# A change to a kernel

A Trainium2 kernel in raw Bass. Each change is traced through the code before it is run; then its result is given, and at the end why.

## The kernel

This version passes the check below. Parts that the changes do not touch are left out, as marked.

~~~python
import math
from contextlib import ExitStack
import concourse.bass as bass
from concourse import mybir
F32 = mybir.dt.float32
I32 = mybir.dt.int32
BF16 = mybir.dt.bfloat16
ALU = mybir.AluOpType
ACT = mybir.ActivationFunctionType
AX = mybir.AxisListType.X
P = 128
BANK = 512
LN_EPS = 1e-5
BN_EPS = 1e-5
GT = 8
GE = GT * P
CLS = 8
NZB = 4
ZT = 4
NZS = 4
NY = 26
NOH = 15
LNT = 14
HEAD = 512
HC = 4
HB = 8
NRING = 8
HEAD_ENDS = (209, 296, 362, 418, 467, HEAD)
HEAD_NODES = (5, 6, 7, 8, 9, 9)
SUM_NODES = 256
HALF = 32
NABS = 8
NHOH = 4
REL_STEP = 1
WIN_BLOCK = 12
WINS = (64, 72, 80, 88, 96, 108, 116, 124, 134, 142, 152)
WIN = max(WINS)
DONE_GROUP, DONE_NODES, DONE_STEP = 176, 9216, 5
REGS = 32
SP_EVERY, SP_FIRST, NSP = 50, 58, 3
ACT_BATCH, ACT_REST, ACT_EPI, ACT_TILES, NACT = 13, 64, 10, 9, 2
def rgcn_kernel(nc, x, src, dst, etype, weight, basis, comp, bias, res_w, res_b, gamma, beta, out):
    N, F = x.shape
    E = src.shape[0]
    R = comp.shape[0]
    NT = math.ceil(N / P)
    LAST = N - (NT - 1) * P
    NQ = NT // 2
    NCH = math.ceil(NT * P / BANK)
    NCLS = R // CLS
    NG = math.ceil(E / GE)
    LE = E - (NG - 1) * GE
    NTILES = math.ceil(E / P)
    HG = HEAD // GT
    NGZ = NG - HG
    GA, GB = math.ceil(NGZ / 2), NGZ // 2
    EH = HEAD * P
    HR = HEAD // HC
    NHB = HEAD // HB
    NHK = len(HEAD_ENDS)
    NZT = NTILES - HEAD
    NLN = NT // LNT
    assert NLN + 2 == F // CLS + 1 and NT % 2 == 0 and NT % LNT == 0 and CLS * F == BANK and F == 64 and R == 2 * HALF
    assert 64 < GB <= GA <= P and HEAD % GT == 0 and HEAD % HB == 0 and HR <= P and len(WINS) * WIN_BLOCK == NGZ
    units = [(g, range(GT)) for g in range(NGZ - 1)] + [(NGZ - 1, range(NZT - (NGZ - 1) * GT))]
    seq = [(HEAD + g * GT + i, u, k, len(tiles)) for u, (g, tiles) in enumerate(units) for k, i in enumerate(tiles)]
    assert len(seq) == NZT
    unit_end = [n for n, (_, _, k, size) in enumerate(seq) if k == size - 1]
    act_tile_at = []
    for a in range(ACT_TILES):
        rows = (a + 1) * P
        if rows <= ACT_BATCH * NHB:
            act_tile_at.append(rows * (NZT * 0.82) / (ACT_BATCH * NHB) + 40)
        else:
            act_tile_at.append(NZT * 0.82 + (rows - ACT_BATCH * NHB) * 0.36 + 40)
    owner, queue_at, nsp, nact = {}, 0, 0, 0
    for u, (_, tiles) in enumerate(units):
        queue_at += len(tiles)
        if u >= len(units) - 2:
            continue
        if nact < ACT_TILES and queue_at >= act_tile_at[nact]:
            owner[unit_end[u]] = ("act", nact)
# ... lines 83 to 88 left out
    pool_tiles = [t for t in range(NZT) if t not in owner]
    pool_nth = {t: q for q, t in enumerate(pool_tiles)}
    def window(u):
        return WINS[u // WIN_BLOCK]
    chunk_of = [sum(t >= end for end in HEAD_ENDS) for t in range(HEAD)]
    chunk_from = (0,) + HEAD_ENDS[:-1]
    METAS = ["key", "lo", "hi", ("idx", 0), ("rel", 0), ("wgt", 0), ("idx", 1), ("rel", 1), ("wgt", 1), "hstats", "zstats"]
    METAS_AT = 4
    HKEYS_AT, ZROWS_AT = 2, 3
    EPI = 2 * BANK
    NEPI = math.ceil(NT * P / EPI)
    EPI_EARLY = DONE_NODES // EPI
    epi_width = [min(BANK, NT * P // 2 - n * BANK) for n in range(NEPI)]
    done_unit = DONE_GROUP - HG - 1
    epi_after = [unit_end[done_unit] + (n + 1) * DONE_STEP for n in range(EPI_EARLY)]
    assert DONE_NODES % EPI == 0 and epi_after[-1] + NOH + 1 < NZT
    DUMP = NT * P
    ROWS = DUMP + P
# ... lines 107 to 115 left out
    HEAD_FROM, HEAD_UNTIL = 4, unit_end[done_unit] - 2 * NOH
# ... lines 117 to 124 left out
    table = nc.dram_tensor("z_table", [NCLS * N * CLS, F], F32)
    accd = nc.dram_tensor("acc_rows", [ROWS, F], F32)
    hd = nc.dram_tensor("head_rows", [NHB, P, HB * F], F32)
    wd = nc.dram_tensor("w_full", [P, HALF * F], F32)
    with ExitStack() as ctx:
        def sb(name, shape, dt=F32):
            return ctx.enter_context(nc.sbuf_tensor(name, shape, dt))
        def sem(name):
            return ctx.enter_context(nc.semaphore(name))
        ARENA = NT * P + SUM_NODES + 16
        NCLEAR, NSC = math.ceil(ARENA / 2048), SUM_NODES * HALF // 2048
        acc = sb("acc", [P, ARENA])
# ... lines 137 to 139 left out
        dst_i, src_i, ety_i = (zr_i[:, k] for k in range(3))
        rel_f, idx_f, wgt_f = zr_f[:, 0], zr_f[:, 1], zr_f[:, 3]
# ... lines 142 to 148 left out
        def rest(size):
            free[0] += size
            assert free[0] <= NCH * BANK
            return rflat[:, free[0] - size:free[0]]
# ... lines 153 to 155 left out
        ab = rest(NABS * 2 * F).rearrange("p (s a f) -> p s a f", s=NABS, f=F)
# ... lines 157 to 167 left out
        oh = shared[:, NY * F:NY * F + NOH * WIN].rearrange("p (s n) -> p s n", n=WIN)
# ... lines 169 to 188 left out
        off_i = sb("off_i", [1, HEAD], I32)
        chunk_i = sb("chunk_i", [1, NHK], I32)
        chunk_f = sb("chunk_f", [1, NHK])
        over = sb("over", [1, 2 * NHK + len(WINS)])
        hm = sb("hm", [P, 2, 3, HB])
        hw = sb("hw", [P, 2, HB, 2])
        ident = sb("ident", [P, P])
        stack2 = sb("stack2", [P, F])
# ... lines 197 to 201 left out
        compT = sb("compT", [R, R])
        resw_sb = sb("resw_sb", [F, 2 * F])
        cols = sb("cols", [P, 4])
        gstat = sb("gstat", [P, 2, 3])
        base_i = sb("base_i", [1, NGZ], I32)
        flag_f = sb("flag_f", [1, 2])
        flag_i = sb("flag_i", [1, 1], I32)
        bst = sb("bst", [P, NEPI, 6])
# ... lines 210 to 218 left out
        gyn = sb("gyn", [P, F])
        gsum = sb("gsum", [P, F])
        zps = ctx.enter_context(nc.psum_tensor("zps", [P, NZB, BANK], F32))
        aps = ctx.enter_context(nc.psum_tensor("aps", [P, 2, BANK], F32))
        mps = ctx.enter_context(nc.psum_tensor("mps", [P, 2, BANK], F32))
        mflat = mps[:, :, :].rearrange("p b n -> p (b n)")
        s_x = [sem(f"s_x{c}") for c in range(NLN)]
# ... lines 226 to 231 left out
        s_pz, s_ez, s_ed = sem("s_pz"), sem("s_ez"), sem("s_ed")
# ... lines 233 to 240 left out
        s_met, s_mt, s_me = sem("s_met"), sem("s_mt"), sem("s_me")
# ... lines 242 to 245 left out
        s_oh, s_agg, s_acc = sem("s_oh"), sem("s_agg"), sem("s_acc")
# ... lines 247 to 249 left out
        s_hoh, s_hagg, s_hadd, s_rel, s_flush, s_hout = (
            sem(n) for n in ("s_hoh", "s_hagg", "s_hadd", "s_rel", "s_flush", "s_hout"))
# ... lines 252 to 255 left out
        s_e1, s_eh, s_ey, s_bst, s_st, s_sc, s_o, s_oc, s_out = (
            sem(n) for n in ("s_e1", "s_eh", "s_ey", "s_bst", "s_st", "s_sc", "s_o", "s_oc", "s_out"))
        s_cols = sem("s_cols")
        AHEAD = 2
# ... lines 260 to 266 left out
        emptied = {s_ez: 0, s_ed: 0}
# ... lines 268 to 287 left out
        def bank_of(job):
            return zps[:, at[job] % NZB, :]
        NST = NCLS // ZT
        STORES = [(t, h) for t in range(NT) for h in range(NST)]
        zview = table[:, :].rearrange("(n r) f -> n (r f)", r=R)
        def head_due(n):
            return max(0, min(NHB, int((62 + 3.05 * n - 34) / (1.28 * HB))))
        def evac_done_of_store(n):
            return 1 + ZT * (n + 1)
        def table_landed(e):
            for k in range(NZS):
                e.wait_ge(s_zst[k], 16 * len(range(k, len(STORES), NZS)))
        def head_stored(e):
            for k in range(NRING):
                e.wait_ge(s_hst[k], 16 * len(range(k, NHB, NRING)))
        def fast_path_flag(e):
            e.wait_ge(s_flag, 1)
            return e.value_load(flag_i[0:1, 0:1], min_val=0, max_val=1)
        def fetch(e, regs, t, r, to, landed):
            u = seq[t][1]
            ch, g = divmod(u, GA)
            if r % REGS == 0:
                e.load(regs, last_rows[g:g + 1, ch, r:r + REGS])
            at_row = e.snap(regs[r % REGS], min_val=0, max_val=NCLS * N * CLS - 1)
            e.dma_start(to[r:r + 1, :], table[bass.ds(at_row, 1), :]).then_inc(landed, 16)
        block = ctx.enter_context(nc.Block())
        @block.sync
        def _(e):
            xv = x[0:(NT - 1) * P, :].rearrange("(t p) f -> p t f", p=P)
# ... lines 317 to 322 left out
            for arr, to in ((dst, dst_i), (src, src_i), (etype, ety_i), (weight, wgt_f)):
                g1 = EH + GA * GE
                e.dma_start(to[0:GA, 0, :], arr[EH:g1].rearrange("(g n) -> g n", n=GE)).then_inc(s_zin, 16)
                e.dma_start(to[0:64, 1, :], arr[g1:g1 + 64 * GE].rearrange("(g n) -> g n", n=GE)).then_inc(s_zin, 16)
                e.dma_start(to[64:GB - 1, 1, :], arr[g1 + 64 * GE:(NG - 1) * GE].rearrange("(g n) -> g n", n=GE)).then_inc(s_zin, 16)
                e.dma_start(to[GB - 1:GB, 1, 0:LE], arr[E - LE:E].rearrange("(g n) -> g n", n=LE)).then_inc(s_zin, 16)
                if arr is not weight:
                    e.dma_start(to[GB - 1:GB, 1, LE:GE], arr[E - (GE - LE):E].rearrange("(g n) -> g n", n=GE - LE)).then_inc(s_zin, 16)
            def store_head(b):
                e.wait_ge(s_hg[b % NRING], 16 * HB * (b // NRING + 1))
                e.dma_start(hd[b, :, :], ring[:, b % NRING, :, :].rearrange("p i f -> p (i f)")).then_inc(s_hst[b % NRING], 16)
# ... lines 334 to 396 left out
        def _(e):
            e.memset(ident[:, :], 0.0).then_inc(s_pc, 1)
            e.memset(stack2[:, :], 0.0).then_inc(s_pc, 1)
            e.memset(lower[:, :], 0.0).then_inc(s_pc, 1)
            e.memset(ones[:, :], 1.0)
            e.wait_ge(s_pc, 3)
            e.affine_select(out=ident[:, :], in_=ident[:, :], compare_op=ALU.not_equal, fill=1.0,
                            base=0, pattern=[[-1, P]], channel_multiplier=1).then_inc(s_cst, 1)
            e.affine_select(out=lower[:, :], in_=lower[:, :], compare_op=ALU.is_ge, fill=1.0,
                            base=0, pattern=[[1, P]], channel_multiplier=-1).then_inc(s_cst, 1)
            e.affine_select(out=stack2[:, :], in_=stack2[:, :], compare_op=ALU.not_equal, fill=1.0,
                            base=0, pattern=[[-1, F]], channel_multiplier=1).then_inc(s_pc, 1)
            e.wait_ge(s_pc, 4)
            e.affine_select(out=stack2[:, :], in_=stack2[:, :], compare_op=ALU.not_equal, fill=1.0,
                            base=-F, pattern=[[-1, F]], channel_multiplier=1).then_inc(s_cst, 1)
            e.iota(iota[:, :], [[1, max(HEAD_NODES) * HALF]], base=0, channel_multiplier=0,
                   allow_small_or_imprecise_dtypes=True).then_inc(s_cst, 1)
            e.iota(dumprow[:, :], [[1, 1]], base=DUMP, channel_multiplier=1,
                   allow_small_or_imprecise_dtypes=True).then_inc(s_cst, 1)
            e.wait_ge(s_hidx, 1)
            for t in range(HEAD):
                b, i = divmod(t, HB)
                if i == 0 and b >= NRING:
                    e.wait_ge(s_hst[b % NRING], 16 * (b // NRING))
                e.indirect_dma_start(out=ring[:, b % NRING, i, :], out_offset=None, in_=x,
                                     in_offset=bass.IndirectOffsetOnAxis(ap=idx_all[:, t:t + 1], axis=0)
                                     ).then_inc(s_hg[b % NRING], 16)
            flag = fast_path_flag(e)
            table_landed(e)
            with e.If(flag < 1):
                e.wait_ge(s_g["me"], 1)
                e.wait_ge(s_g["clr"], 16 * math.ceil(ROWS // P * F / 2048))
                with e.Fori(0, NTILES) as t:
                    e.tensor_copy(gidx[:, :], idx_all[:, bass.ds(t, 1)]).then_inc(s_g["idx"], 1)
                    e.wait_ge(s_g["idx"], t + 1)
                    e.sem_inc(s_g["go"], 1)
                    e.indirect_dma_start(out=gy[:, :], out_offset=None, in_=table[:, :],
                                         in_offset=bass.IndirectOffsetOnAxis(ap=gidx[:, :], axis=0)).then_inc(s_g["y"], 16)
                    e.wait_ge(s_g["sum"], t + 1)
                    e.sem_inc(s_g["go"], 1)
                    e.indirect_dma_start(out=accd[:, :], out_offset=bass.IndirectOffsetOnAxis(ap=gsidx[:, :], axis=0),
                                         in_=gsum[:, :], in_offset=None, compute_op=ALU.add).then_inc(s_g["add"], 16)
                    e.wait_ge(s_g["add"], t * 16 + 16)
            with e.Else():
                e.wait_ge(s_me, len(METAS))
                for q, t in enumerate(pool_tiles):
                    col = seq[t][0]
                    if q >= NY:
                        e.wait_ge(s_agg, pool_tiles[q - NY] + 1)
                    e.indirect_dma_start(out=ys[:, q % NY, :], out_offset=None, in_=table[:, :],
                                         in_offset=bass.IndirectOffsetOnAxis(ap=idx_all[:, col:col + 1], axis=0)
                                         ).then_inc(s_y[q % NY], 16)
        @block.scalar
        def _(e):
            def head_rows(arr):
                return arr[0:EH].rearrange("(p n) -> p n", p=HR)
# ... lines 453 to 463 left out
            def take(job, to, frm):
                e.wait_ge(s_pz, at[job] + 1)
                e.activation(to, frm, ACT.Copy).then_inc(s_ez, 1)
            def square(c):
                e.wait_ge(s_xc, c + 1)
                if c >= 2:
                    e.wait_ge(s_var, c - 1)
                e.activation(sq[:, c % 2, :, :], xr[:, c * LNT:(c + 1) * LNT, :], ACT.Square).then_inc(s_sq, 1)
            def deviation(c):
                e.wait_ge(s_var, c + 1)
                e.activation(mom[:, 3, c * LNT:(c + 1) * LNT], mom[:, 2, c * LNT:(c + 1) * LNT], ACT.Sqrt).then_inc(s_dev, 1)
# ... lines 475 to 491 left out
            def second_part(c):
                n = X0 + c
                w = min(BANK, NT * P - c * BANK)
                e.wait_ge(s_rem, n + 1)
                e.activation(xp[F:P, c, 0, 0:w], rem[F:P, n % 2, 0:w], ACT.Copy).then_inc(s_p2, 1)
            def products(c):
                for n in range(c * BANK // P * NST, min((c + 1) * BANK // P, NT) * NST):
                    t, h = STORES[n]
                    rows = LAST if t == NT - 1 else P
                    if n == NZS - 1:
                        e.wait_ge(s_wd, 16)
                    if n >= NZS:
                        e.wait_ge(s_zst[n % NZS], 16 * (n // NZS))
                    for i in range(ZT):
                        job = ("z", h * ZT + i, t)
                        take(job, zst[0:rows, n % NZS, i, :], bank_of(job)[0:rows, :])
# ... lines 508 to 525 left out
            for n in range(NEPI):
                w = epi_width[n]
                e.wait_ge(s_pz, at["r", n] + 1)
                e.activation(res[:, n, 0:w], bank_of(("r", n))[:, 0:w], ACT.Relu, bias=cols[:, 1:2]).then_inc(s_ez, 1)
            def shifted(n):
                w = epi_width[n]
                e.wait_ge(s_e1, n + 1)
                e.activation(acc[:, n * EPI:n * EPI + w], zps[:, n % NZB, 0:w], ACT.Relu, bias=cols[:, 0:1]).then_inc(s_eh, 1)
            flag = fast_path_flag(e)
            with e.If(flag >= 1):
                def clear(to):
                    w = to.shape[1]
                    return e.activation(to, ones[:, 0:1].broadcast_to([P, w]), ACT.Copy, scale=0.0)
                head_stored(e)
                e.wait_ge(s_me, len(METAS))
                for a in range(0, ARENA, 2048):
                    clear(acc[:, a:min(a + 2048, ARENA)]).then_inc(s_acc, 1)
                table_landed(e)
                for a in range(0, SUM_NODES * HALF, 2048):
# ... lines 545 to 548 left out
                def fetch_rows(count):
                    for n in range(fetched_rows[0], min(fetched_rows[0] + count, ACT_TILES * P)):
                        a, r = divmod(n, P)
                        if r == 0 and a >= NACT:
                            e.wait_ge(s_agg, tiles_of_queue["act"][a - NACT] + 1)
                        fetch(e, regs, tiles_of_queue["act"][a], r, act_rows[:, a % NACT, :], s_act[a % NACT])
                        fetched_rows[0] = n + 1
# ... lines 556 to 601 left out
        def _(e):
            steps = {s_dv: 0, s_tail: 0, s_g["fix"]: 0}
            def link(ins, s=s_dv):
                steps[s] += 1
                ins.then_inc(s, 1)
                e.wait_ge(s, steps[s])
# ... lines 608 to 611 left out
            def take_head(to_all):
                return e.tensor_copy(to_all[:, 0:HEAD].rearrange("p (g i) -> p i g", i=HC),
                                     mflat[:, 0:HC * P].rearrange("p (i g) -> p i g", i=HC)[:, :, 0:HR])
            def centre(c):
                t0, t1 = c * LNT, (c + 1) * LNT
                e.wait_ge(s_x[c], 32 if c == NLN - 1 else 16)
                link(e.tensor_reduce(mom[:, 0, t0:t1], xr[:, t0:t1, :], AX, ALU.add))
                link(e.tensor_scalar(mom[:, 1, t0:t1], mom[:, 0, t0:t1], 1.0 / F, None, ALU.mult))
                e.tensor_tensor(xr[:, t0:t1, :], xr[:, t0:t1, :],
                                mom[:, 1, t0:t1].unsqueeze(2).broadcast_to([P, LNT, F]), ALU.subtract).then_inc(s_xc, 1)
            def variance(c):
                t0, t1 = c * LNT, (c + 1) * LNT
                e.wait_ge(s_sq, c + 1)
                link(e.tensor_reduce(mom[:, 2, t0:t1], sq[:, c % 2, :, :], AX, ALU.add))
                e.tensor_scalar(mom[:, 2, t0:t1], mom[:, 2, t0:t1], 1.0 / F, LN_EPS, ALU.mult, ALU.add).then_inc(s_var, 1)
            def scale(c):
                t0, t1 = c * LNT, (c + 1) * LNT
                e.wait_ge(s_dev, c + 1)
                e.reciprocal(mom[:, 3, t0:t1], mom[:, 3, t0:t1]).then_inc(s_ln, 1)
            def duplicate(c):
                t0, t1 = c * BANK // P, min((c + 1) * BANK // P, NT)
                e.wait_ge(s_ln, math.ceil(t1 / LNT))
                if c >= 2:
                    e.wait_ge(s_pz, at["x", c - 2] + 1)
                e.tensor_tensor(xdup[:, c % 2, 0:t1 - t0, :, :],
                                xr[:, t0:t1, :].unsqueeze(2).broadcast_to([P, t1 - t0, 2, F]),
                                mom[:, 3, t0:t1].unsqueeze(2).unsqueeze(3).broadcast_to([P, t1 - t0, 2, F]),
                                ALU.mult).then_inc(s_dup, 1)
# ... lines 640 to 669 left out
            def stats_of_head():
                e.tensor_copy(base_h.rearrange("p (g i) -> p i g", i=HC),
                              mps[0:1, 0, 0:HC * P].rearrange("p (i g) -> p i g", i=HC)[:, :, 0:HR])
                e.tensor_copy(span_h.rearrange("p (g i) -> p i g", i=HC),
                              mps[0:1, 1, 0:HC * P].rearrange("p (i g) -> p i g", i=HC)[:, :, 0:HR]).then_inc(s_me, 1)
                link(e.engine_nop())
                for k, (a, b) in enumerate(zip(chunk_from, HEAD_ENDS)):
# ... lines 677 to 683 left out
                e.tensor_copy(chunk_i[:, :], chunk_f[:, :])
                link(e.tensor_copy(off_i[:, :], base_h))
            def stats_of_groups():
                e.tensor_copy(base_i[:, :], mps[0:1, 0, 0:NGZ])
                e.tensor_reduce(flag_f[:, 0:1], mps[0:1, 0, DONE_GROUP - HG:NGZ], AX, ALU.min)
                for k, w in enumerate(WINS):
                    at_k = 2 * NHK + k
                    last = e.tensor_reduce(over[:, at_k:at_k + 1], mps[0:1, 1, k * WIN_BLOCK:(k + 1) * WIN_BLOCK], AX, ALU.max)
                last.then_inc(s_me, 1)
                e.wait_ge(s_me, len(METAS))
                for k, w in enumerate(WINS):
                    at_k = 2 * NHK + k
                    last = e.tensor_scalar(over[:, at_k:at_k + 1], over[:, at_k:at_k + 1], float(w - 1), None, ALU.subtract)
                link(last)
                link(e.tensor_scalar(flag_f[:, 0:1], flag_f[:, 0:1], float(DONE_NODES), None, ALU.is_ge))
                link(e.tensor_reduce(flag_f[:, 1:2], over[:, :], AX, ALU.max))
                e.scalar_tensor_tensor(out=flag_i[:, :], in0=flag_f[:, 1:2], scalar=0.0, in1=flag_f[:, 0:1],
                                       op0=ALU.is_le, op1=ALU.mult).then_inc(s_flag, 1)
            def tiles_of(a):
                return a[0:HR, :].rearrange("p (c n) -> p c n", c=HC)
            def base_of_tiles():
                return hspan[0:HR, 0, :].unsqueeze(2).broadcast_to([HR, HC, P])
            def keys_of_head():
                e.wait_ge(s_hin, 16 * 3)
                e.tensor_reduce(hspan[0:HR, 0, :], tiles_of(hdst_i), AX, ALU.min)
                link(e.tensor_reduce(hspan[0:HR, 1, :], tiles_of(hdst_i), AX, ALU.max))
                link(e.tensor_tensor(hspan[0:HR, 1, :], hspan[0:HR, 1, :], hspan[0:HR, 0, :], ALU.subtract))
                e.tensor_scalar(hmod_i[0:HR, :], hety_i[0:HR, :], HALF - 1, None, ALU.bitwise_and)
                link(e.tensor_tensor(tiles_of(hkey_f), tiles_of(hdst_i), base_of_tiles(), ALU.subtract))
                link(e.scalar_tensor_tensor(out=hkey_f[0:HR, :], in0=hkey_f[0:HR, :], scalar=float(HALF), in1=hmod_i[0:HR, :],
                                            op0=ALU.mult, op1=ALU.add))
                link(e.tensor_scalar(hmask_f[0:HR, :], hety_i[0:HR, :], float(HALF), None, ALU.is_ge))
                link(e.tensor_tensor(hhi_f[0:HR, :], hlo_f[0:HR, :], hmask_f[0:HR, :], ALU.mult))
                e.tensor_tensor(hlo_f[0:HR, :], hlo_f[0:HR, :], hhi_f[0:HR, :], ALU.subtract).then_inc(s_met, 1)
            def rows_of_table(ch, g):
                e.wait_ge(s_zin, 16 * 19)
                e.tensor_reduce(gstat[0:g, ch, 0:1], dst_i[0:g, ch, :], AX, ALU.min)
                e.scalar_tensor_tensor(out=last_rows[0:g, ch, :], in0=src_i[0:g, ch, GE - P:GE], scalar=float(R),
                                       in1=ety_i[0:g, ch, GE - P:GE], op0=ALU.mult, op1=ALU.add)
                link(e.tensor_reduce(gstat[0:g, ch, 1:2], dst_i[0:g, ch, :], AX, ALU.max))
                e.tensor_scalar(rel_f[0:g, ch, :], dst_i[0:g, ch, :], gstat[0:g, ch, 0:1], None, ALU.subtract)
                e.tensor_tensor(gstat[0:g, ch, 2:3], gstat[0:g, ch, 1:2], gstat[0:g, ch, 0:1], ALU.subtract)
                e.scalar_tensor_tensor(out=idx_f[0:g, ch, :], in0=src_i[0:g, ch, :], scalar=float(R),
                                       in1=ety_i[0:g, ch, :], op0=ALU.mult, op1=ALU.add).then_inc(s_met, 1)
            def take_meta(n):
                what = METAS[n]
                e.wait_ge(s_mt, n + 1)
                if what == "hstats":
                    stats_of_head()
                elif what == "zstats":
                    stats_of_groups()
                elif n < 3:
                    take_head({"key": rel_all, "lo": wgt_all, "hi": hi_all}[what]).then_inc(s_me, 1)
                else:
                    to_all = {"idx": idx_all, "rel": rel_all, "wgt": wgt_all}[what[0]]
                    c0, g = HEAD + what[1] * GA * GT, (GA, GB)[what[1]]
                    e.tensor_copy(to_all[:, c0:c0 + g * GT].rearrange("p (g i) -> p i g", i=GT),
                                  mflat.rearrange("p (i g) -> p i g", i=GT)[:, :, 0:g]).then_inc(s_me, 1)
# ... lines 742 to 765 left out
            def moments(n):
                w = epi_width[n]
                y = acc[:, n * EPI:n * EPI + w]
                e.wait_ge(s_eh, n + 1)
                e.tensor_tensor(y, y, res[:, n, 0:w], ALU.add).then_inc(s_ey, 1)
                e.wait_ge(s_ey, n + 1)
                if n < NEPI - 1:
                    e.bn_stats(bst[:, n, :], y).then_inc(s_bst, 1)
                else:
                    e.bn_stats(bst[0:F, n, :], y[0:F, :])
                    e.bn_stats(bst[F:P, n, :], y[F:P, 0:w - (P - LAST)]).then_inc(s_bst, 1)
            flag = fast_path_flag(e)
            with e.If(flag < 1):
# ... lines 779 to 787 left out
                with e.Fori(0, NTILES) as t:
# ... lines 789 to 804 left out
                    e.wait_ge(s_g["y"], t * 16 + 16)
                    e.tensor_scalar(gyn[:, :], gy[:, :], gdst[:, 1:2], None, ALU.mult).then_inc(s_g["tc"], 1)
                    e.wait_ge(s_g["mm"], t + 1)
                    e.tensor_copy(gsum[:, :], mps[:, 1, 0:F]).then_inc(s_g["sum"], 1)
                for q in range(NQ):
                    e.wait_ge(s_g["tp"], q + 1)
                    e.tensor_copy(acc[0:F, 2 * q * P:(2 * q + 1) * P], aps[0:F, q % 2, 0:P])
                    e.tensor_copy(acc[F:P, (2 * q + 1) * P:(2 * q + 2) * P], aps[F:P, q % 2, 0:P]).then_inc(s_g["back"], 1)
                e.engine_nop().then_inc(s_sum, 1)
                for n in range(EPI_EARLY):
                    moments(n)
            with e.Else():
                regs = [[e.alloc_register(f"off{k}_{i}") for i in range(HB)] for k in range(2)]
                added = [0]
                def add_up(u):
                    added[0] += 1
                    base = e.value_load(base_i[0:1, u:u + 1], min_val=0, max_val=N - 1)
                    e.wait_ge(s_agg, unit_end[u] + 1)
                    e.wait_ge(s_acc, u + NCLEAR)
                    win = acc[:, bass.ds(base, window(u))]
                    e.tensor_tensor(win, win, aps[:, u % 2, 0:window(u)], ALU.add).then_inc(s_acc, 1)
                def add_head(t):
                    b, i = divmod(t, HB)
                    w = HEAD_NODES[chunk_of[t]] * HALF
                    off = e.snap(regs[b % 2][i], min_val=0, max_val=SUM_NODES * HALF - w)
                    e.wait_ge(s_hagg, t + 1)
                    e.wait_ge(s_hadd, t)
                    e.wait_ge(s_flush, NSC * (chunk_of[t] + 1))
                    win = sacc[:, bass.ds(off, w)]
                    e.tensor_tensor(win, win, mps[:, t % 2, 0:w], ALU.add).then_inc(s_hadd, 1)
                for kind, t, *_ in sums:
                    if kind == "tile":
                        col, u, k, size = seq[t]
                        w = window(u)
                        if t >= NOH:
                            e.wait_ge(s_agg, t - NOH + 1)
                        e.tensor_scalar(oh[:, t % NOH, 0:w], iota[:, 0:w], rel_all[:, col:col + 1], wgt_all[:, col:col + 1],
                                        ALU.is_equal, ALU.mult).then_inc(s_oh, 1)
                        if k == size - 1 and u >= 1:
                            add_up(u - 1)
                        if t - NOH - 1 in epi_after:
                            moments(epi_after.index(t - NOH - 1))
                    elif kind == "centre":
# ... lines 848 to 853 left out
                        e.tensor_tensor(rows, rows, hm[:, b % 2, 0, :].unsqueeze(2).broadcast_to([P, HB, F]),
                                        ALU.subtract).then_inc(s_hc, 1)
                    elif kind == "spread":
                        e.wait_ge(s_hsq, t + 1)
                        link(e.tensor_reduce(hm[:, t % 2, 1, :], hsq[:, :, :], AX, ALU.add), s_tail)
                        e.tensor_scalar(hm[:, t % 2, 1, :], hm[:, t % 2, 1, :], 1.0 / F, LN_EPS, ALU.mult, ALU.add).then_inc(s_hvar, 1)
                    elif kind == "factor":
                        e.wait_ge(s_hdev, t + 1)
# ... lines 862 to 867 left out
                    elif kind == "head":
                        w = HEAD_NODES[chunk_of[t]] * HALF
                        if t >= NHOH:
                            e.wait_ge(s_hagg, t - NHOH + 1)
                        e.tensor_scalar(hoh[:, t % NHOH, 0:w], iota[:, 0:w], rel_all[:, t:t + 1], None,
                                        ALU.is_equal).then_inc(s_hoh, 1)
                        if t not in chunk_from:
                            add_head(t - 1)
                        if t + 1 in HEAD_ENDS:
                            add_head(t)
                    elif kind == "flush":
                        base = e.value_load(chunk_i[0:1, t:t + 1], min_val=0, max_val=N - 1)
                        e.wait_ge(s_rel, t + 1)
                        e.wait_ge(s_acc, NCLEAR + added[0])
                        win = acc[0:F, bass.ds(base, SUM_NODES)]
                        e.tensor_tensor(win, win, zps[0:F, NZB - 1, 0:SUM_NODES], ALU.add).then_inc(s_hout, 1)
                        e.wait_ge(s_hout, t + 1)
                add_up(len(units) - 1)
                e.wait_ge(s_acc, len(units) + NCLEAR)
                e.engine_nop().then_inc(s_sum, 1)
            for n in range(EPI_EARLY, NEPI):
# ... lines 889 to 919 left out
        def _(e):
            def transpose(to, frm, k):
                return e.matmul(to, lhsT=frm, rhs=ident[0:k, 0:k], is_transpose=True, start=True, stop=True)
            def bank(job):
                if at[job] >= NZB:
                    e.wait_ge(*nth[jobs[at[job] - NZB]])
                return bank_of(job)
            def head_tiles(frm):
                for i in range(HC):
                    last = transpose(mflat[:, i * P:i * P + HR], frm[0:HR, i * P:(i + 1) * P], HR)
                return last
# ... lines 931 to 946 left out
            def transposed_x(c):
                b = bank(("x", c))
                t0, t1 = c * BANK // P, min((c + 1) * BANK // P, NT)
                e.wait_ge(s_dup, c + 1)
                for t in range(t0, t1):
                    last = transpose(b[:, (t - t0) * P:(t - t0 + 1) * P],
                                     xdup[:, c % 2, t - t0, :, :].rearrange("p a f -> p (a f)"), P)
                last.then_inc(s_pz, 1)
            def three_parts(to, stationary, moving):
                for a, (px, pw) in enumerate(((0, 0), (0, 1), (1, 2))):
                    last = e.matmul(to, lhsT=stationary(px, pw), rhs=moving(px, pw), start=(a == 0), stop=(a == 2))
                return last
            def product(c, t):
                b = bank(("z", c, t))
                ch, n0 = divmod(t * P, BANK)
                if c == 0 and n0 == 0:
                    e.wait_ge(s_xo, ch + 1)
                    e.wait_ge(s_p2, X0 + ch + 1)
                three_parts(b, lambda px, pw: xp[:, ch, px, n0:n0 + P],
                            lambda px, pw: wp[:, pw, c * CLS:(c + 1) * CLS, :].rearrange("p r f -> p (r f)")).then_inc(s_pz, 1)
            def residual(c):
                b = bank(("r", c))
                for ch in range(2 * c, min(2 * c + 2, NCH)):
                    tiles = min(BANK, NT * P - ch * BANK) // P
                    for h in range(2):
                        last = three_parts(
                            b[h * F:(h + 1) * F, (ch - 2 * c) * 2 * P:(ch - 2 * c) * 2 * P + tiles // 2 * P],
                            lambda px, pw: wp[:, pw, R, :],
                            lambda px, pw: xp[:, ch, px, 0:tiles * P].rearrange("p (t a n) -> p t a n", a=2, n=P)[:, :, h, :])
                last.then_inc(s_pz, 1)
            def meta(n):
                what = METAS[n]
                if n:
                    e.wait_ge(s_me, n)
                if what == "hstats":
                    for k in range(2):
                        for i in range(HC):
                            last = transpose(mps[0:1, k, i * P:i * P + HR], hspan[0:HR, k, i:i + 1], HR)
                    last.then_inc(s_mt, 1)
                elif what == "zstats":
                    for k, b in ((0, 0), (2, 1)):
                        transpose(mps[0:1, b, 0:GA], gstat[0:GA, 0, k:k + 1], GA)
                        last = transpose(mps[0:1, b, GA:NGZ], gstat[0:GB, 1, k:k + 1], GB)
                    last.then_inc(s_mt, 1)
                elif n < 3:
                    e.wait_ge(s_met, 1)
                    head_tiles({"key": hkey_f, "lo": hlo_f, "hi": hhi_f}[what]).then_inc(s_mt, 1)
                else:
                    frm, ch = {"idx": idx_f, "rel": rel_f, "wgt": wgt_f}[what[0]], what[1]
                    g = (GA, GB)[ch]
                    e.wait_ge(s_met, ch + 2)
                    for i in range(GT):
                        last = transpose(mflat[:, i * P:i * P + g], frm[0:g, ch, i * P:(i + 1) * P], g)
                    last.then_inc(s_mt, 1)
            for c in range(NCH + AHEAD):
                if c < NCH:
# ... lines 1003 to 1011 left out
            def sum_halves(n):
                if n == 0:
                    e.wait_ge(s_ez, emptied[s_ez])
                if n >= NZB:
                    e.wait_ge(s_eh, n - NZB + 1)
                w = epi_width[n]
                both = acc[:, n * EPI:n * EPI + 2 * w].rearrange("p (t a n) -> p t a n", a=2, n=P)
                for h in range(2):
                    last = e.matmul(zps[h * F:(h + 1) * F, n % NZB, 0:w], lhsT=stack2[:, :], rhs=both[:, :, h, :],
                                    start=True, stop=True)
                last.then_inc(s_e1, 1)
            flag = fast_path_flag(e)
            with e.If(flag < 1):
                e.wait_ge(s_g["me"], 1)
                with e.Fori(0, NTILES) as t:
                    e.wait_ge(s_g["bcast"], t + 1)
                    transpose(mps[:, 0, 0:P], gdstb[:, :], P).then_inc(s_g["row"], 1)
                    e.wait_ge(s_g["tc"], t + 1)
                    e.matmul(mps[:, 1, 0:F], lhsT=geq[:, :], rhs=gyn[:, :], start=True, stop=True).then_inc(s_g["mm"], 1)
                e.wait_ge(s_g["back"], 16)
                for q in range(NQ):
                    if q >= 2:
                        e.wait_ge(s_g["back"], 16 + q - 1)
                    transpose(aps[:, q % 2, 0:P], xo[:, 2 * q:2 * q + 2, :].rearrange("p t f -> p (t f)"), P).then_inc(s_g["tp"], 1)
                e.wait_ge(s_sum, 1)
                for n in range(EPI_EARLY):
                    sum_halves(n)
            with e.Else():
                by_relation = sacc.rearrange("p (n r) -> p r n", r=HALF)
                for kind, t, *r in sums:
                    if kind == "tile":
                        _, u, k, size = seq[t]
                        if k == 0 and u >= 2:
                            e.wait_ge(s_acc, u - 1 + NCLEAR)
                        if t in pool_nth:
                            q = pool_nth[t]
                            e.wait_ge(s_y[q % NY], 16 * (q // NY + 1))
                            rows = ys[:, q % NY, :]
                        elif owner[t][0] == "sp":
# ... lines 1051 to 1056 left out
                            rows = act_rows[:, j % NACT, :]
                        e.wait_ge(s_oh, t + 1)
                        h, w = (k % 2) * F, window(u)
                        e.matmul(aps[h:h + F, u % 2, 0:w], lhsT=rows, rhs=oh[:, t % NOH, 0:w],
                                 start=(k < 2), stop=(k >= size - 2)).then_inc(s_agg, 1)
                        if t in epi_after:
                            if t == epi_after[0]:
                                e.wait_ge(s_acc, done_unit + 1 + NCLEAR)
                                e.wait_ge(s_hout, NHK)
                            sum_halves(epi_after.index(t))
                    elif kind == "head":
                        w = HEAD_NODES[chunk_of[t]] * HALF
                        e.wait_ge(s_hab, t + 1)
                        e.wait_ge(s_hoh, t + 1)
                        if t >= 2:
                            e.wait_ge(s_hadd, t - 1)
                        e.matmul(mps[:, t % 2, 0:w], lhsT=ab[:, t % NABS, :, :].rearrange("p a f -> p (a f)"),
                                 rhs=hoh[:, t % NHOH, 0:w], start=True, stop=True).then_inc(s_hagg, 1)
                    elif kind == "relations":
                        if r[0] == 0:
                            e.wait_ge(s_wf, 16)
                            e.wait_ge(s_hadd, HEAD_ENDS[t])
                            if t:
                                e.wait_ge(s_hout, t)
# ... lines 1081 to 1083 left out
                        if r[0] + REL_STEP == HALF:
                            last.then_inc(s_rel, 1)
            e.wait_ge(s_sum, 1)
            for n in range(EPI_EARLY, NEPI):
# ... lines 1088 to 1098 left out
_INS = ["x", "src", "dst", "edge_type_64", "edge_weight1", "L0_gnn_basis", "L0_gnn_comp", "L0_gnn_bias",
        "L0_gnn_res_w", "L0_gnn_res_b", "L0_gnn_gamma", "L0_gnn_beta"]
def kernel(**inputs):
# ... lines 1102 to 1106 left out
    for name in _INS:
# ... lines 1108 to 1111 left out
        args.append(nc.dram_tensor(f"in_{name}", a.shape, mybir.dt.from_np(a.dtype), kind="ExternalInput").ap())
    shape = inputs["x"].shape
    args.append(nc.dram_tensor("out_x", shape, F32, kind="ExternalOutput").ap())
# ... lines 1115 to 1118 left out
~~~

## The check

Each version is built for the chip and then run in the instruction-level simulator with its race detector on. The run must end, and the outputs must be finite and agree with the reference within bounds. A version can fail by a data race, a semaphore race, a deadlock, NaN or inf, wrong values, a read of memory that it has not written, or a refusal by the build. The simulator fills memory that was never written with NaN and refuses most reads of bytes that still belong to an earlier tile.

## Change 1, to the kernel above

~~~diff
--- before.py
+++ after.py
@@ -18,8 +18,11 @@
 NZB = 4
 ZT = 4
 NZS = 4
-NY = 26
-NOH = 15
+NY = 36
+NOH = 20
+UT = 4
+NAP = 4
+LAG = 2
 LNT = 14
 HEAD = 512
 HC = 4
@@ -30,10 +33,11 @@
 SUM_NODES = 256
 HALF = 32
 NABS = 8
-NHOH = 4
+NHOH = 5
+NHP = 4
 REL_STEP = 1
 WIN_BLOCK = 12
-WINS = (64, 72, 80, 88, 96, 108, 116, 124, 134, 142, 152)
+WINS = (36, 40, 46, 50, 54, 60, 64, 68, 72, 76, 82)
 WIN = max(WINS)
 DONE_GROUP, DONE_NODES, DONE_STEP = 176, 9216, 5
 REGS = 32
@@ -62,8 +66,9 @@
     NLN = NT // LNT
     assert NLN + 2 == F // CLS + 1 and NT % 2 == 0 and NT % LNT == 0 and CLS * F == BANK and F == 64 and R == 2 * HALF
     assert 64 < GB <= GA <= P and HEAD % GT == 0 and HEAD % HB == 0 and HR <= P and len(WINS) * WIN_BLOCK == NGZ
-    units = [(g, range(GT)) for g in range(NGZ - 1)] + [(NGZ - 1, range(NZT - (NGZ - 1) * GT))]
-    seq = [(HEAD + g * GT + i, u, k, len(tiles)) for u, (g, tiles) in enumerate(units) for k, i in enumerate(tiles)]
+    NU = GT // UT
+    units = [range(u * UT, min((u + 1) * UT, NZT)) for u in range(math.ceil(NZT / UT))]
+    seq = [(HEAD + t, u, k, len(tiles)) for u, tiles in enumerate(units) for k, t in enumerate(tiles)]
     assert len(seq) == NZT
     unit_end = [n for n, (_, _, k, size) in enumerate(seq) if k == size - 1]
     act_tile_at = []
@@ -74,9 +79,9 @@
         else:
             act_tile_at.append(NZT * 0.82 + (rows - ACT_BATCH * NHB) * 0.36 + 40)
     owner, queue_at, nsp, nact = {}, 0, 0, 0
-    for u, (_, tiles) in enumerate(units):
+    for u, tiles in enumerate(units):
         queue_at += len(tiles)
-        if u >= len(units) - 2:
+        if u >= len(units) - 2 * NU or u % NU < NU - 1:
             continue
         if nact < ACT_TILES and queue_at >= act_tile_at[nact]:
             owner[unit_end[u]] = ("act", nact)
@@ -89,7 +94,7 @@
     pool_tiles = [t for t in range(NZT) if t not in owner]
     pool_nth = {t: q for q, t in enumerate(pool_tiles)}
     def window(u):
-        return WINS[u // WIN_BLOCK]
+        return WINS[u // (WIN_BLOCK * NU)]
     chunk_of = [sum(t >= end for end in HEAD_ENDS) for t in range(HEAD)]
     chunk_from = (0,) + HEAD_ENDS[:-1]
     METAS = ["key", "lo", "hi", ("idx", 0), ("rel", 0), ("wgt", 0), ("idx", 1), ("rel", 1), ("wgt", 1), "hstats", "zstats"]
@@ -99,7 +104,7 @@
     NEPI = math.ceil(NT * P / EPI)
     EPI_EARLY = DONE_NODES // EPI
     epi_width = [min(BANK, NT * P // 2 - n * BANK) for n in range(NEPI)]
-    done_unit = DONE_GROUP - HG - 1
+    done_unit = (DONE_GROUP - HG) * NU - 1
     epi_after = [unit_end[done_unit] + (n + 1) * DONE_STEP for n in range(EPI_EARLY)]
     assert DONE_NODES % EPI == 0 and epi_after[-1] + NOH + 1 < NZT
     DUMP = NT * P
@@ -189,7 +194,7 @@
         off_i = sb("off_i", [1, HEAD], I32)
         chunk_i = sb("chunk_i", [1, NHK], I32)
         chunk_f = sb("chunk_f", [1, NHK])
-        over = sb("over", [1, 2 * NHK + len(WINS)])
+        over = sb("over", [1, 2 * NHK + NU * len(WINS)])
         hm = sb("hm", [P, 2, 3, HB])
         hw = sb("hw", [P, 2, HB, 2])
         ident = sb("ident", [P, P])
@@ -202,8 +207,8 @@
         compT = sb("compT", [R, R])
         resw_sb = sb("resw_sb", [F, 2 * F])
         cols = sb("cols", [P, 4])
-        gstat = sb("gstat", [P, 2, 3])
-        base_i = sb("base_i", [1, NGZ], I32)
+        gstat = sb("gstat", [P, 2, 3, NU])
+        base_i = sb("base_i", [1, NGZ * NU], I32)
         flag_f = sb("flag_f", [1, 2])
         flag_i = sb("flag_i", [1, 1], I32)
         bst = sb("bst", [P, NEPI, 6])
@@ -219,7 +224,7 @@
         gyn = sb("gyn", [P, F])
         gsum = sb("gsum", [P, F])
         zps = ctx.enter_context(nc.psum_tensor("zps", [P, NZB, BANK], F32))
-        aps = ctx.enter_context(nc.psum_tensor("aps", [P, 2, BANK], F32))
+        aps = ctx.enter_context(nc.psum_tensor("aps", [P, NAP, 2 * BANK // NAP], F32))
         mps = ctx.enter_context(nc.psum_tensor("mps", [P, 2, BANK], F32))
         mflat = mps[:, :, :].rearrange("p b n -> p (b n)")
         s_x = [sem(f"s_x{c}") for c in range(NLN)]
@@ -304,12 +309,13 @@
             e.wait_ge(s_flag, 1)
             return e.value_load(flag_i[0:1, 0:1], min_val=0, max_val=1)
         def fetch(e, regs, t, r, to, landed):
-            u = seq[t][1]
-            ch, g = divmod(u, GA)
+            ch, g = divmod(seq[t][1] // NU, GA)
             if r % REGS == 0:
                 e.load(regs, last_rows[g:g + 1, ch, r:r + REGS])
             at_row = e.snap(regs[r % REGS], min_val=0, max_val=NCLS * N * CLS - 1)
             e.dma_start(to[r:r + 1, :], table[bass.ds(at_row, 1), :]).then_inc(landed, 16)
+        def head_psum(t):
+            return (mps[:, 0, :], mps[:, 1, :], zps[:, 0, :], zps[:, 1, :])[t % NHP]
         block = ctx.enter_context(nc.Block())
         @block.sync
         def _(e):
@@ -684,16 +690,15 @@
                 e.tensor_copy(chunk_i[:, :], chunk_f[:, :])
                 link(e.tensor_copy(off_i[:, :], base_h))
             def stats_of_groups():
-                e.tensor_copy(base_i[:, :], mps[0:1, 0, 0:NGZ])
-                e.tensor_reduce(flag_f[:, 0:1], mps[0:1, 0, DONE_GROUP - HG:NGZ], AX, ALU.min)
+                spans = over[:, 2 * NHK:].rearrange("p (h k) -> p h k", h=NU)
+                e.tensor_copy(base_i[:, :].rearrange("p (g h) -> p h g", h=NU),
+                              mps[0:1, 0, 0:NU * NGZ].rearrange("p (h g) -> p h g", h=NU))
+                e.tensor_reduce(spans, mps[0:1, 1, 0:NU * NGZ].rearrange("p (h k g) -> p h k g", h=NU, g=WIN_BLOCK),
+                                AX, ALU.max).then_inc(s_me, 1)
+                e.wait_ge(s_me, len(METAS))
+                e.tensor_reduce(flag_f[:, 0:1], base_i[:, done_unit + 1:NGZ * NU], AX, ALU.min)
                 for k, w in enumerate(WINS):
-                    at_k = 2 * NHK + k
-                    last = e.tensor_reduce(over[:, at_k:at_k + 1], mps[0:1, 1, k * WIN_BLOCK:(k + 1) * WIN_BLOCK], AX, ALU.max)
-                last.then_inc(s_me, 1)
-                e.wait_ge(s_me, len(METAS))
-                for k, w in enumerate(WINS):
-                    at_k = 2 * NHK + k
-                    last = e.tensor_scalar(over[:, at_k:at_k + 1], over[:, at_k:at_k + 1], float(w - 1), None, ALU.subtract)
+                    last = e.tensor_scalar(spans[:, :, k:k + 1], spans[:, :, k:k + 1], float(w - 1), None, ALU.subtract)
                 link(last)
                 link(e.tensor_scalar(flag_f[:, 0:1], flag_f[:, 0:1], float(DONE_NODES), None, ALU.is_ge))
                 link(e.tensor_reduce(flag_f[:, 1:2], over[:, :], AX, ALU.max))
@@ -716,13 +721,16 @@
                 link(e.tensor_tensor(hhi_f[0:HR, :], hlo_f[0:HR, :], hmask_f[0:HR, :], ALU.mult))
                 e.tensor_tensor(hlo_f[0:HR, :], hlo_f[0:HR, :], hhi_f[0:HR, :], ALU.subtract).then_inc(s_met, 1)
             def rows_of_table(ch, g):
+                def parts(a):
+                    return a[0:g, ch, :].rearrange("p (h n) -> p h n", h=NU)
+                low, high, span = (gstat[0:g, ch, k, :] for k in range(3))
                 e.wait_ge(s_zin, 16 * 19)
-                e.tensor_reduce(gstat[0:g, ch, 0:1], dst_i[0:g, ch, :], AX, ALU.min)
+                e.tensor_reduce(low, parts(dst_i), AX, ALU.min)
                 e.scalar_tensor_tensor(out=last_rows[0:g, ch, :], in0=src_i[0:g, ch, GE - P:GE], scalar=float(R),
                                        in1=ety_i[0:g, ch, GE - P:GE], op0=ALU.mult, op1=ALU.add)
-                link(e.tensor_reduce(gstat[0:g, ch, 1:2], dst_i[0:g, ch, :], AX, ALU.max))
-                e.tensor_scalar(rel_f[0:g, ch, :], dst_i[0:g, ch, :], gstat[0:g, ch, 0:1], None, ALU.subtract)
-                e.tensor_tensor(gstat[0:g, ch, 2:3], gstat[0:g, ch, 1:2], gstat[0:g, ch, 0:1], ALU.subtract)
+                link(e.tensor_reduce(high, parts(dst_i), AX, ALU.max))
+                e.tensor_tensor(parts(rel_f), parts(dst_i), low.unsqueeze(2).broadcast_to([g, NU, UT * P]), ALU.subtract)
+                e.tensor_tensor(span, high, low, ALU.subtract)
                 e.scalar_tensor_tensor(out=idx_f[0:g, ch, :], in0=src_i[0:g, ch, :], scalar=float(R),
                                        in1=ety_i[0:g, ch, :], op0=ALU.mult, op1=ALU.add).then_inc(s_met, 1)
             def take_meta(n):
@@ -815,14 +823,17 @@
                     moments(n)
             with e.Else():
                 regs = [[e.alloc_register(f"off{k}_{i}") for i in range(HB)] for k in range(2)]
-                added = [0]
+                bases = [e.alloc_register(f"base{k}") for k in range(GT)]
+                added, heads = [0], []
                 def add_up(u):
                     added[0] += 1
-                    base = e.value_load(base_i[0:1, u:u + 1], min_val=0, max_val=N - 1)
+                    if u % GT == 0:
+                        e.load(bases, base_i[0:1, u:u + GT])
+                    base = e.snap(bases[u % GT], min_val=0, max_val=N - 1)
                     e.wait_ge(s_agg, unit_end[u] + 1)
                     e.wait_ge(s_acc, u + NCLEAR)
                     win = acc[:, bass.ds(base, window(u))]
-                    e.tensor_tensor(win, win, aps[:, u % 2, 0:window(u)], ALU.add).then_inc(s_acc, 1)
+                    e.tensor_tensor(win, win, aps[:, u % NAP, 0:window(u)], ALU.add).then_inc(s_acc, 1)
                 def add_head(t):
                     b, i = divmod(t, HB)
                     w = HEAD_NODES[chunk_of[t]] * HALF
@@ -831,7 +842,7 @@
                     e.wait_ge(s_hadd, t)
                     e.wait_ge(s_flush, NSC * (chunk_of[t] + 1))
                     win = sacc[:, bass.ds(off, w)]
-                    e.tensor_tensor(win, win, mps[:, t % 2, 0:w], ALU.add).then_inc(s_hadd, 1)
+                    e.tensor_tensor(win, win, head_psum(t)[:, 0:w], ALU.add).then_inc(s_hadd, 1)
                 for kind, t, *_ in sums:
                     if kind == "tile":
                         col, u, k, size = seq[t]
@@ -840,8 +851,8 @@
                             e.wait_ge(s_agg, t - NOH + 1)
                         e.tensor_scalar(oh[:, t % NOH, 0:w], iota[:, 0:w], rel_all[:, col:col + 1], wgt_all[:, col:col + 1],
                                         ALU.is_equal, ALU.mult).then_inc(s_oh, 1)
-                        if k == size - 1 and u >= 1:
-                            add_up(u - 1)
+                        if k == size - 1 and u >= LAG:
+                            add_up(u - LAG)
                         if t - NOH - 1 in epi_after:
                             moments(epi_after.index(t - NOH - 1))
                     elif kind == "centre":
@@ -871,10 +882,9 @@
                             e.wait_ge(s_hagg, t - NHOH + 1)
                         e.tensor_scalar(hoh[:, t % NHOH, 0:w], iota[:, 0:w], rel_all[:, t:t + 1], None,
                                         ALU.is_equal).then_inc(s_hoh, 1)
-                        if t not in chunk_from:
-                            add_head(t - 1)
-                        if t + 1 in HEAD_ENDS:
-                            add_head(t)
+                        heads.append(t)
+                        while len(heads) > (0 if t + 1 in HEAD_ENDS else LAG):
+                            add_head(heads.pop(0))
                     elif kind == "flush":
                         base = e.value_load(chunk_i[0:1, t:t + 1], min_val=0, max_val=N - 1)
                         e.wait_ge(s_rel, t + 1)
@@ -882,7 +892,8 @@
                         win = acc[0:F, bass.ds(base, SUM_NODES)]
                         e.tensor_tensor(win, win, zps[0:F, NZB - 1, 0:SUM_NODES], ALU.add).then_inc(s_hout, 1)
                         e.wait_ge(s_hout, t + 1)
-                add_up(len(units) - 1)
+                for u in range(len(units) - LAG, len(units)):
+                    add_up(u)
                 e.wait_ge(s_acc, len(units) + NCLEAR)
                 e.engine_nop().then_inc(s_sum, 1)
             for n in range(EPI_EARLY, NEPI):
@@ -985,8 +996,9 @@
                     last.then_inc(s_mt, 1)
                 elif what == "zstats":
                     for k, b in ((0, 0), (2, 1)):
-                        transpose(mps[0:1, b, 0:GA], gstat[0:GA, 0, k:k + 1], GA)
-                        last = transpose(mps[0:1, b, GA:NGZ], gstat[0:GB, 1, k:k + 1], GB)
+                        for h in range(NU):
+                            transpose(mps[0:1, b, h * NGZ:h * NGZ + GA], gstat[0:GA, 0, k, h:h + 1], GA)
+                            last = transpose(mps[0:1, b, h * NGZ + GA:(h + 1) * NGZ], gstat[0:GB, 1, k, h:h + 1], GB)
                     last.then_inc(s_mt, 1)
                 elif n < 3:
                     e.wait_ge(s_met, 1)
@@ -1041,8 +1053,8 @@
                 for kind, t, *r in sums:
                     if kind == "tile":
                         _, u, k, size = seq[t]
-                        if k == 0 and u >= 2:
-                            e.wait_ge(s_acc, u - 1 + NCLEAR)
+                        if k == 0 and u >= NAP:
+                            e.wait_ge(s_acc, u - NAP + 1 + NCLEAR)
                         if t in pool_nth:
                             q = pool_nth[t]
                             e.wait_ge(s_y[q % NY], 16 * (q // NY + 1))
@@ -1057,7 +1069,7 @@
                             rows = act_rows[:, j % NACT, :]
                         e.wait_ge(s_oh, t + 1)
                         h, w = (k % 2) * F, window(u)
-                        e.matmul(aps[h:h + F, u % 2, 0:w], lhsT=rows, rhs=oh[:, t % NOH, 0:w],
+                        e.matmul(aps[h:h + F, u % NAP, 0:w], lhsT=rows, rhs=oh[:, t % NOH, 0:w],
                                  start=(k < 2), stop=(k >= size - 2)).then_inc(s_agg, 1)
                         if t in epi_after:
                             if t == epi_after[0]:
@@ -1068,9 +1080,11 @@
                         w = HEAD_NODES[chunk_of[t]] * HALF
                         e.wait_ge(s_hab, t + 1)
                         e.wait_ge(s_hoh, t + 1)
-                        if t >= 2:
-                            e.wait_ge(s_hadd, t - 1)
-                        e.matmul(mps[:, t % 2, 0:w], lhsT=ab[:, t % NABS, :, :].rearrange("p a f -> p (a f)"),
+                        if t == 0:
+                            e.wait_ge(s_ez, emptied[s_ez])
+                        if t >= NHP:
+                            e.wait_ge(s_hadd, t - NHP + 1)
+                        e.matmul(head_psum(t)[:, 0:w], lhsT=ab[:, t % NABS, :, :].rearrange("p a f -> p (a f)"),
                                  rhs=hoh[:, t % NHOH, 0:w], start=True, stop=True).then_inc(s_hagg, 1)
                     elif kind == "relations":
                         if r[0] == 0:
~~~

### Trace

1. The diff in order.
- Constants: NY 26→36, NOH 15→20, new UT=4, NAP=4, LAG=2, NHOH 4→5, NHP=4, smaller WINS (largest 82).
- Units: 4 tiles instead of 8, NU=2 per group; `owner`, `window` and `done_unit` rescaled.
- `over`, `gstat` and `base_i` grow.
- PSUM `aps` goes from [P,2,512] to [P,4,256].
- `fetch` finds its group with `// NU`; `head_psum` adds zps banks 0 and 1.
- `stats_of_groups`, `rows_of_table` and zstats `meta` work on half groups.
- `add_up` takes bases from registers; adds lag by LAG units or heads.
- PE waits use NAP and NHP.

2. Sizes. The asserts give NT=98, NGZ=132, HG=64, so NG=196 and E lies in (199680, 200704]. The slice of `shared` read as ys plus oh was 26*64+15*152=3944 words and is now 36*64+20*82=3944, so the region does not grow. The small SBUF tiles grow by roughly a kilobyte each at most. With s_y indexed modulo NY, ten more semaphores may exist; the names printed suggest fewer than the 256 on the core, of which some are reserved. Nothing refuses here.

3. zstats. For k=0 the transposes write mps bank 0, columns h*132..h*132+131, so 264 of 512. The sources are `gstat[0:GA, 0, k, h:h+1]`, written by `rows_of_table`, and meta 3 onwards waits s_met up to ch+2. `base_i` viewed as "(g h)" gives base_i[2g+h], which is unit u=2g+h. `spans` takes [1,2,11] from [1,2,11,12], matching. The reduce over `base_i[:, done_unit + 1:...]` starts at 224 = (176-64)*2 and follows a wait on s_me, raised by a later VectorE op than the copy. The indices agree.

4. `rows_of_table`. `low` is written by the first reduce and read by the `rel_f` subtract. Between them stands a `link` on the third instruction, whose completion wait covers the first, issued earlier on the FIFO VectorE queue. `span` is read only after s_met. Closed.

5. Base registers. `e.load(bases, base_i[0:1, u:u + GT])` runs at u=0, 8, ..., 256; the last reads 256..263 of 264. Each base is snapped in use order before the next load. In bounds.

6. Could the longer lag deadlock? PE at unit u, k=0, waits s_acc ≥ u-3+NCLEAR, so adds 0..u-4. At u=4 that is add 0, issued by VectorE after oh of tile 11 (end of unit 2), which needs s_agg ≥ 4. Oh 11 needs no s_agg, since 11<20. Middle: oh 403 needs s_agg ≥ 384, while add_up(98) needs 396; PE gets there with adds up to 94. Epilogue: epi_after[0]=895+5=900 waits for 224 adds. add_up(223) follows oh 903 and needs s_agg ≥ 896, already met. For the last units the tail loop issues both remaining adds. No cycle.

7. Heads. PE at head t≥4 waits s_hadd ≥ t-3, so head t-4 has left the bank. VectorE issues add t-2 after hoh t, and hoh t needs s_hagg ≥ t-4. The list drains at each HEAD_ENDS, and "relations" waits s_hadd ≥ HEAD_ENDS[t]. The four head buffers are four separate banks (mps 0, mps 1, zps 0, zps 1), while "relations" is read from zps bank 3. Earlier zps readers on ScalarE are closed by `e.wait_ge(s_ez, emptied[s_ez])` at t == 0; VectorE readers precede hoh 0 on the FIFO queue. sum_halves waits s_hout ≥ NHK before reusing zps. Loading of the head offset registers lies in left-out lines and is not judged.

8. `aps` slots in bytes. Each slot is 256*4=1024 bytes, so slots 0 and 1 share the first 2 KiB bank and slots 2 and 3 the second. First question: does `start=(k < 2)` clear another unit's bits? Unit 5 (slot 1) starts after unit 4 (slot 0) has issued all its matmuls, and only bits are cleared, not data. k=0 and k=1 use different quadrants. Accumulation therefore survives.

9. Second question on `aps`: can PE write a bank while VectorE reads the other half? VectorE reads slot u-2 in `add_up(u - LAG)` after `e.wait_ge(s_agg, unit_end[u] + 1)` for that unit. Take add_up(220), slot 0: it waits s_agg ≥ 884 and is issued after oh of tile 891. PE then holds one-hots through tile 891 and may begin tile 884, unit 221, slot 1. Its k==0 wait is s_acc ≥ 218+NCLEAR, i.e. adds 0 to 217 only. Nothing orders tile 884's matmul on partitions 0-63 of bank 0 against VectorE reading partitions 0-127 of bank 0. Where PE trails on gathers, VectorE sits at that s_agg wait and starts exactly as unit 220 ends, so the overlap is ordinary. The Trainium skill's PSUM page states that a TensorE write and a VectorE read on one bank and quadrant collide even at disjoint columns. Before the change, units u and u+1 lay in separate banks. LAG=2 separates u from u-2, but PE may be in u-1 at that moment, and for even u that is the same bank.

10. Fallback path. `transpose(aps[:, q % 2, 0:P], ...)` now uses slots 0 and 1, both in bank 0. At q=3 PE waits s_g["back"] ≥ 18, meaning copies 0 and 1 are done; VectorE may be copying q=2 from slot 0 while PE writes slot 1. The same conflict appears.

11. Which path runs? The last group is padded with `arr[E - (GE - LE):E]`. If E were 200000, LE=320 and the pad is 704 edges: half 0 would then hold the last 320 edges plus E-704..E-513, spanning 704 edges against window 82, which is sized for 512. That could turn the flag to 0. E is not printed, so this stays a possibility. The fallback would keep the values right but meets step 10.

12. Remaining places. `fetch` divides the unit by NU and owner tiles end odd units, so `last_rows` (the last P edges of a group) still matches. `HEAD_UNTIL` becomes 895-2-38=855 (unit_end minus 2*NOH=40 gives 855), and epi_after[-1]+21=961 is below NZT for any E in range. Nothing else breaks.

13. Weighing. Indices, windows, waits and slot reuse hold up at the byte level. The fault is the halved `aps` slot: two consecutive units share a bank, with PE writing one and VectorE reading the other unordered, on either path. The forecast is a PSUM bank conflict reported as a race. The doubt is whether the detector counts disjoint columns of a bank as a conflict; if not, the version would pass.

Verdict before the run: it fails with a data race (chance of passing: 38 in 100).

### Result

The version failed with a data race.

~~~text
PsumBankConflict: PSUM bank conflict (core 0): DVE READ(aps) and the earlier PE WRITE(aps) both use PSUM bank 4, partitions 0-31, and nothing orders them: the earlier instruction is PE instruction #5938 and engine DVE is only synchronized with PE instructions through #5937.
Prior Instruction I-52494 :  PE Matmult out=[dt.float32@aps_set+256:[[1024, 128], [1, 128]]] in=[dt.float32@ident_set:[[128, 128], [1, 128]], dt.float32@zst_set+128:[[8192, 128], [1, 128]]] start_tensor_calc=True stop_tensor_calc=True is_transpose=True tile_size=(128, 128) tile_position=(0, 0)  update:S[s_g_tp]++1
Current Instruction I-36623 : DVE TensorCopy wait:S[s_g_tp]>=1 out=[dt.float32@acc_set:[[12816, 64], [1, 128]]] in=[dt.float32@aps_set:[[1024, 64], [1, 128]]] 
~~~

## Trying a fix

Step 10 found it. PE #5938 is the `q=1` transpose into `aps_set+256`, slot 1; the DVE copy waiting `s_g_tp>=1` is `q=0` in slot 0, covered only through #5937. Halved slots put both in bank 4. Step 9's sharing needs mending too.

~~~diff
--- before.py
+++ after.py
@@ -817,6 +817,6 @@
                 for q in range(NQ):
                     e.wait_ge(s_g["tp"], q + 1)
-                    e.tensor_copy(acc[0:F, 2 * q * P:(2 * q + 1) * P], aps[0:F, q % 2, 0:P])
-                    e.tensor_copy(acc[F:P, (2 * q + 1) * P:(2 * q + 2) * P], aps[F:P, q % 2, 0:P]).then_inc(s_g["back"], 1)
+                    e.tensor_copy(acc[0:F, 2 * q * P:(2 * q + 1) * P], aps[0:F, q % 2 * (NAP // 2), 0:P])
+                    e.tensor_copy(acc[F:P, (2 * q + 1) * P:(2 * q + 2) * P], aps[F:P, q % 2 * (NAP // 2), 0:P]).then_inc(s_g["back"], 1)
                 e.engine_nop().then_inc(s_sum, 1)
                 for n in range(EPI_EARLY):
@@ -831,5 +831,5 @@
                         e.load(bases, base_i[0:1, u:u + GT])
                     base = e.snap(bases[u % GT], min_val=0, max_val=N - 1)
-                    e.wait_ge(s_agg, unit_end[u] + 1)
+                    e.wait_ge(s_agg, unit_end[min(u | 1, len(units) - 1)] + 1)
                     e.wait_ge(s_acc, u + NCLEAR)
                     win = acc[:, bass.ds(base, window(u))]
@@ -1045,5 +1045,5 @@
                     if q >= 2:
                         e.wait_ge(s_g["back"], 16 + q - 1)
-                    transpose(aps[:, q % 2, 0:P], xo[:, 2 * q:2 * q + 2, :].rearrange("p t f -> p (t f)"), P).then_inc(s_g["tp"], 1)
+                    transpose(aps[:, q % 2 * (NAP // 2), 0:P], xo[:, 2 * q:2 * q + 2, :].rearrange("p t f -> p (t f)"), P).then_inc(s_g["tp"], 1)
                 e.wait_ge(s_sum, 1)
                 for n in range(EPI_EARLY):
@@ -1055,5 +1055,5 @@
                         _, u, k, size = seq[t]
                         if k == 0 and u >= NAP:
-                            e.wait_ge(s_acc, u - NAP + 1 + NCLEAR)
+                            e.wait_ge(s_acc, (u | 1) - NAP + 1 + NCLEAR)
                         if t in pool_nth:
                             q = pool_nth[t]
~~~

The fallback alternates slots 0 and 2, in separate banks, and its `back` wait closes reuse. On the fast path units share a bank in pairs: adds wait for the whole pair, and PE enters a bank only after both earlier adds. Add `u-3` follows the last one-hot of `u-1`, before even unit `u`, so no cycle arises. Step 11's padding may still choose the fallback; a second fault hidden on either path is the remaining risk. Chance of passing: 82 in 100.

The patched version passed the check.

The pass confirms that putting the fallback's neighbouring transposes in separate banks removes the reported fault, so the patch cures it; these lines add no wait; it was not run on a chip. The `s_agg` and `s_acc` hunks follow step 9 and are not proven, since no run tested them alone. With them an even unit's add also waits for the matmuls of its odd neighbour. That no cycle arises rests on the left-out order of `sums`.

## Why change 1 failed

The deciding rule is on the Trainium skill's PSUM page: a TensorE write and a VectorE read must not meet in one bank and quadrant, even at disjoint columns. Before the change the same unordered pair was safe because `aps` had two slots of BANK words, one bank each. On a chip an overlap in time could return wrong data, by that page's measurements (this kernel was not run on one).

The trace in hindsight. The forecast was right. Step 10 named the kind of pair with q=2 and q=3; the detector reported the first such pair, copy q=0 against transpose q=1. Step 9 names the same sharing on the fast path, which no message showed.

The failing run settles step 13's doubt: the detector does count disjoint columns of one bank. Neither run settles step 11, whether padding turns the flag to 0: the message shows fallback instructions without saying why, and the patch leaves the padding alone. The pass therefore does not show that the fast path ran. Step 8's tile order and step 7's order of VectorE zps readers rest partly on left-out lines.

The patched version keeps NAP=4 and LAG=2. Its fallback puts neighbouring transposes in separate banks, and its fast path treats the two units of a bank as a pair.

To carry over. When a change cuts a PSUM buffer into slots smaller than 2 KiB, check every user of the buffer, fallback paths included, for accesses by two different engines to one bank and one 32-partition quadrant that nothing orders; byte-disjoint slots are not enough.
